# A change to a kernel

A Trainium2 kernel in raw Bass. Each change is traced through the code before it is run; then its result is given, and at the end why.

## The inputs

From the reference program:

~~~python
kernel_name = 'mk_adj_preln_d4_adj_r2_8a1602'
~~~

The reference program's inputs, by name, type and shape:

~~~text
x: float32 [64, 128, 256]
adj: float32 [128, 128]
L0_gnn_Wq: float32 [256, 256]
L0_gnn_Wk: float32 [256, 256]
L0_gnn_Wv: float32 [256, 256]
L1_gnn_Wq: float32 [256, 256]
L1_gnn_bq: float32 [256]
L1_gnn_Wk: float32 [256, 256]
L1_gnn_bk: float32 [256]
L1_gnn_Wv: float32 [256, 256]
L1_gnn_bv: float32 [256]
L1_gnn_Wo: float32 [256, 256]
L1_gnn_bo: float32 [256]
L2_gnn_W: float32 [256, 256]
L2_gnn_a: float32 [512, 1]
L2_gnn_beta: float32 [1]
L3_gnn_weight: float32 [256, 256]
L3_gnn_bias: float32 [256]
~~~

## The kernel

This version passes the check below.

~~~python
from contextlib import ExitStack
import concourse.bass as bass
from concourse import mybir
ALU = mybir.AluOpType
ACT = mybir.ActivationFunctionType
F32 = mybir.dt.float32
F32R = mybir.dt.float32r
AX_X = mybir.AxisListType.X
def four_layer_graph_kernel(nc, x, adj, L0_gnn_Wq, L0_gnn_Wk, L0_gnn_Wv,
                            L1_gnn_Wq, L1_gnn_bq, L1_gnn_Wk, L1_gnn_bk, L1_gnn_Wv, L1_gnn_bv,
                            L1_gnn_Wo, L1_gnn_bo, L2_gnn_W, L2_gnn_a, L2_gnn_beta,
                            L3_gnn_weight, L3_gnn_bias, out):
    B, N, D = x.shape
    P = 128
    GB = 4
    G = B // GB
    C = D // P
    GN = GB * N
    GD = GB * D
    H = 8
    HD = D // H
    R = P // HD
    PB = 2
    NP = B // PB
    EPS = 1e-05
    ALPHA = 0.2
    BIG = 1000000000.0
    TINY = 1e-30
    assert N == P and GN == 512 and C == 2 and R == 4
    ctx = ExitStack()
    with ctx:
        def sb(name, shape, dt=F32):
            return ctx.enter_context(nc.sbuf_tensor(name, shape, dt))
        def sem(name):
            return ctx.enter_context(nc.semaphore(name))
        ps = ctx.enter_context(nc.psum_tensor("ps", [P, 8, 512], F32))
        xs = sb("xs", [P, B * D])
        adj_n = sb("adj_n", [P, N])
        ident = sb("ident", [P, P])
        ones = sb("ones", [P, P])
        maskb = sb("maskb", [P, N])
        beta_i = sb("beta_i", [P, N])
        beta_c = sb("beta_c", [P, 1])
        deg = sb("deg", [P, 1])
        deg_pos = sb("deg_pos", [P, 1])
        deg_safe = sb("deg_safe", [P, 1])
        deg_pow = sb("deg_pow", [P, 1])
        dis = sb("dis", [P, 1])
        adj_s = sb("adj_s", [P, N])
        norm_adj_t = sb("norm_adj_t", [P, N])
        expo = sb("expo", [P, GB])
        eps_c = sb("eps_c", [P, GB])
        bo_row = sb("bo_row", [P, D])
        b3_row = sb("b3_row", [P, D])
        bq_c = sb("bq_c", [P, C])
        bqs_c = sb("bqs_c", [P, C])
        bk_c = sb("bk_c", [P, C])
        bv_c = sb("bv_c", [P, C])
        bv_rep = sb("bv_rep", [P, C, P])
        a_row = sb("a_row", [P, 2, D])
        wq0 = sb("wq0", [P, C, D])
        wk0 = sb("wk0", [P, C, D])
        wv0 = sb("wv0", [P, C, D])
        wstage = sb("wstage", [P, 4, C * D])
        w_o = sb("w_o", [P, C, D])
        w2x = sb("w2x", [P, C, D + 2])
        w2c = sb("w2c", [P, C, 2])
        w2junk = sb("w2junk", [P, D])
        w2rep = sb("w2rep", [P, C, P])
        m_hi, m_lo = sb("m_hi", [P, C, D], F32R), sb("m_lo", [P, C, D], F32R)
        v0_hi, v0_lo = sb("v0_hi", [P, C, D], F32R), sb("v0_lo", [P, C, D], F32R)
        q1_hi, q1_lo = sb("q1_hi", [P, C, D], F32R), sb("q1_lo", [P, C, D], F32R)
        k1_hi, k1_lo = sb("k1_hi", [P, C, D], F32R), sb("k1_lo", [P, C, D], F32R)
        v1_hi, v1_lo = sb("v1_hi", [P, C, D], F32R), sb("v1_lo", [P, C, D], F32R)
        o1_hi, o1_lo = sb("o1_hi", [P, C, D], F32R), sb("o1_lo", [P, C, D], F32R)
        w3_hi, w3_lo = sb("w3_hi", [P, C, D], F32R), sb("w3_lo", [P, C, D], F32R)
        w2_hi, w2_lo = sb("w2_hi", [P, C, D + 2], F32R), sb("w2_lo", [P, C, D + 2], F32R)
        s2_hi, s2_lo = sb("s2_hi", [P, C, P], F32R), sb("s2_lo", [P, C, P], F32R)
        st = sb("st", [P, GB, 6])
        st_seen = sb("st_seen", [P, 1])
        mv = sb("mv", [P, GB, 2])
        neg_mean = sb("neg_mean", [P, GB])
        veps = sb("veps", [P, GB])
        rstd = sb("rstd", [P, 2, GB])
        nmr = sb("nmr", [P, 2, GB])
        xn = sb("xn", [P, GB, D])
        h_t = sb("h_t", [P, C, GN])
        h_hi = sb("h_hi", [P, C, GN], F32R)
        h_lo = sb("h_lo", [P, C, GN], F32R)
        buf_a = sb("buf_a", [P, C, GN])
        buf_b = sb("buf_b", [P, C, GN])
        vals = sb("vals", [P, 2, GB, D])
        rel = sb("rel", [P, GN])
        rel2 = sb("rel2", [P, GN])
        nrm = sb("nrm", [P, GB])
        rnrm = sb("rnrm", [P, GB])
        sc = wstage[:].rearrange("p (b r) m -> p (b r m)", b=PB).rearrange(
            "p (b r f n) -> p b r f n", b=PB, r=R, f=C)
        mx = sb("mx", [P, PB, R * C])
        pr = sb("pr", [P, 2, PB, R, C, N])
        sums = sb("sums", [P, PB, R * C])
        rinv = sb("rinv", [P, PB, R * C])
        pr_t = sb("pr_t", [P, 2, R, N])
        o_hi = sb("o_hi", [P, C, PB * N], F32R)
        o_lo = sb("o_lo", [P, C, PB * N], F32R)
        s1 = sb("s1", [P, GB])
        e2 = sb("e2", [P, GB, N])
        p2 = sb("p2", [P, GB, N])
        p2_t = sb("p2_t", [P, GB, N])
        elu1 = [pr[:, 0, k].rearrange("p r f n -> p (r f n)") for k in range(2)]
        mx2 = sb("mx2", [P, GB])
        sum2 = sb("sum2", [P, GB])
        ri2 = sb("ri2", [P, GB])
        hn = [pr[:, 1, k].rearrange("p r f n -> p (r f n)").rearrange("p (b d) -> p b d", b=GB) for k in range(2)]
        a_hi = sb("a_hi", [P, 2, C, GN], F32R)
        a_lo = (h_hi, h_lo)
        v_hi, v_lo = [a_hi[:, k].rearrange("p c n -> p (c n)") for k in range(2)]
        rel_hi, rel_lo = [t[:].rearrange("p c n -> p (c n)") for t in (o_hi, o_lo)]
        A_BANK = (5, 2)
        sems = {}
        def S(name):
            if name not in sems:
                sems[name] = sem(name)
            return sems[name]
        w_in, w_in2, x_in, x_out = S("w_in"), S("w_in2"), S("x_in"), S("x_out")
        su_pool, su_dve, su_pe, su_hi, su_lo = S("su_pool"), S("su_dve"), S("su_pe"), S("su_hi"), S("su_lo")
        bn_done, stat_ready, veps_done = S("bn_done"), S("stat_ready"), S("veps_done")
        rstd_done, nmr_ready = S("rstd_done"), S("nmr_ready")
        xn_ready, turned, ht_ready, hi_ready, lo_ready = S("xn_ready"), S("turned"), S("ht_ready"), S("hi_ready"), S("lo_ready")
        def xg(g, b=0, nb=GB):
            return xs[:, bass.ds(g * GD + b * D, nb * D)]
        def bc(ap, reps):
            return ap.unsqueeze(1).broadcast_to([P, reps, N])
        def bcol(ap, cols):
            return ap.unsqueeze(2).broadcast_to([P, ap.shape[1], cols])
        def flat(ap):
            return ap.rearrange("p a n -> p (a n)")
        def f32(ap):
            return ap.bitcast(F32)
        def rows(w):
            return w.rearrange("(c p) f -> p c f", p=P)
        loads = [(wq0[:], rows(L0_gnn_Wq)), (wk0[:], rows(L0_gnn_Wk)), (wv0[:], rows(L0_gnn_Wv)), (adj_n[:], adj)]
        loads2 = [(t[:], v.rearrange("(c p) -> p c", p=P)) for t, v in
                  ((bq_c, L1_gnn_bq), (bk_c, L1_gnn_bk), (bv_c, L1_gnn_bv))]
        loads2 += [(t[:], v.partition_broadcast(P)) for t, v in
                   ((bo_row, L1_gnn_bo), (b3_row, L3_gnn_bias), (beta_c, L2_gnn_beta))]
        loads2 += [(w_o[:], rows(L1_gnn_Wo))]
        loads2 += [(wstage[:, i].rearrange("p (c f) -> p c f", c=C), rows(w))
                   for i, w in enumerate((L1_gnn_Wq, L1_gnn_Wk, L1_gnn_Wv, L3_gnn_weight))]
        loads2 += [(w2x[:, :, 0:D], rows(L2_gnn_W))]
        loads2 += [(a_row[:], L2_gnn_a.rearrange("(t f) o -> (o t) f", t=2).partition_broadcast(P))]
        staged = [(q1_hi, q1_lo), (k1_hi, k1_lo), (v1_hi, v1_lo), (w3_hi, w3_lo)]
        block = ctx.enter_context(nc.Block())
        @block.sync
        def _(sp):
            def load_x(g):
                sp.dma_start(xg(g).rearrange("p (b d) -> p b d", b=GB),
                             x[bass.ds(g * GB, GB)].rearrange("b n d -> n b d")).then_inc(x_in, 16)
            load_x(0)
            with nc.allow_non_contiguous_dma(reason="bias columns"):
                for dst, src in loads:
                    sp.dma_start(dst, src).then_inc(w_in, 16)
                sp.wait_ge(x_in, 16)
                load_x(1)
                for dst, src in loads2:
                    sp.dma_start(dst, src).then_inc(w_in2, 16)
            with sp.Fori(2, G) as g:
                sp.wait_ge(x_in, g * 16)
                load_x(g)
            with sp.Fori(0, G - 1) as g:
                sp.wait_ge(S("fin3"), g + 1)
                sp.dma_start(out[bass.ds(g * GB, GB)].rearrange("b n d -> n b d"),
                             xg(g).rearrange("p (b d) -> p b d", b=GB)).then_inc(x_out, 16)
            for i in range(2):
                sp.wait_ge(S("fin3"), G + i)
                sp.dma_start(out[bass.ds((G - 1) * GB + PB * i, PB)].rearrange("b n d -> n b d"),
                             xg(G - 1, PB * i, PB).rearrange("p (b d) -> p b d", b=PB)).then_inc(x_out, 16)
            sp.wait_ge(x_out, 16 * (G + 1))
        @block.tensor
        def _(pe):
            def proj_t(bank, w_hi, w_lo, part):
                h = h_hi if part == "hi" else h_lo
                for f in range(C):
                    for w in ((w_hi, w_lo) if part == "hi" else (w_hi,)):
                        for c in range(C):
                            m = pe.matmul(ps[:, bank + f, :], w[:, c, f * P:(f + 1) * P], h[:, c, :],
                                          start=(part == "hi" and w is w_hi and c == 0),
                                          stop=(part == "lo" and c == C - 1), skip_group_check=True)
                return m
            def proj_n(o, hs, cols, w_hi, w_lo):
                for i, (h, w) in enumerate(((hs[0], w_hi), (hs[0], w_lo), (hs[1], w_hi))):
                    for c in range(C):
                        m = pe.matmul(o, h[:, c, cols], w[:, c, :], start=(i == 0 and c == 0),
                                      stop=(i == 2 and c == C - 1), skip_group_check=True)
                return m
            def nodes(b):
                return slice(b * N, (b + 1) * N)
            def half_bank(bank, b):
                return ps[:, bank + b // 2, (b % 2) * D:(b % 2 + 1) * D]
            def turn(n, bank):
                pe.wait_ge(xn_ready, n + 1)
                for c in range(C):
                    for b in range(GB):
                        m = pe.transpose(ps[:, bank + c, nodes(b)], xn[:, b, c * P:(c + 1) * P], ident[:])
                m.then_inc(turned, 1)
            pe.wait_ge(su_pool, 1)
            pe.wait_ge(w_in, 16 * len(loads))
            for dc in range(C):
                for ec in range(C):
                    m = pe.matmul(ps[:, dc, 0:D], wq0[:, ec, dc * P:(dc + 1) * P], wk0[:, ec, :],
                                  start=(ec == 0), stop=(ec == C - 1))
            for dc in range(C):
                for ec in range(C):
                    m = pe.transpose(ps[:, 2 + dc, ec * P:(ec + 1) * P], wv0[:, ec, dc * P:(dc + 1) * P], ident[:])
            m.then_inc(su_pe, 1)
            turn(0, 5)
            pe.wait_ge(su_dve, 1)
            def l0(g, first):
                pe.wait_ge(hi_ready, g + 1)
                proj_t(0, m_hi, m_lo, "hi")
                pe.wait_ge(lo_ready, g + 1)
                proj_t(0, m_hi, m_lo, "lo").then_inc(S("g_done"), 1)
                if first:
                    pe.wait_ge(su_dve, 2)
                else:
                    pe.wait_ge(S("fin0"), g)
                v0(0)
                pe.wait_ge(S("gt_ready"), g + 1)
                for b in range(GB):
                    for c in range(C):
                        m = pe.matmul(ps[:, 4, nodes(b)], h_t[:, c, nodes(b)], buf_a[:, c, nodes(b)],
                                      start=(c == 0), stop=(c == C - 1))
                m.then_inc(S("rel_done"), 1)
                v0(1)
                turn(g + 1, 5)
                pe.wait_ge(S("rel_lo_ready"), g + 1)
                pe.wait_ge(S("v_lo_ready"), 2 * g + 1)
                apply_rel(0)
                pe.wait_ge(S("rel2_ready"), g + 1)
                for k in range(GB):
                    m = pe.matmul(ps[:, 7, k:k + 1], rel2[:, nodes(k)], ones[:, 0:1], start=True, stop=True)
                m.then_inc(S("nrm_done"), 1)
                pe.wait_ge(S("v_lo_ready"), 2 * g + 2)
                apply_rel(1).then_inc(S("out0_done"), 1)
            def v0(half):
                for b in (2 * half, 2 * half + 1):
                    m = proj_n(half_bank(2, b), (h_hi, h_lo), nodes(b), v0_hi, v0_lo)
                m.then_inc(S("v_done"), 1)
            def apply_rel(half):
                for b in (2 * half, 2 * half + 1):
                    cols = slice(b * D, (b + 1) * D)
                    for i, (r, v) in enumerate(((rel_hi, v_hi), (rel_hi, v_lo), (rel_lo, v_hi))):
                        m = pe.matmul(half_bank(2, b), r[:, nodes(b)], v[:, cols], start=(i == 0), stop=(i == 2),
                                      skip_group_check=True)
                return m
            l0(0, True)
            pe.wait_ge(S("nrm_ready"), 1)
            pe.wait_ge(su_dve, 3)
            pe.transpose(ps[:, 7, 0:N], adj_s[:], ident[:])
            for c in range(C):
                m = pe.matmul(ps[:, 7, D:2 * D], bv_rep[:, c, :], w_o[:, c, :], start=(c == 0), stop=(c == C - 1))
            m.then_inc(su_pe, 1)
            with pe.Fori(1, G) as g:
                l0(g, False)
            def project_qk(bank, w_hi, w_lo, name):
                for f in range(C):
                    cols = slice(f * P, (f + 1) * P)
                    for i, (w, h) in enumerate(((w_hi, h_hi), (w_lo, h_hi), (w_hi, h_lo))):
                        for c in range(C):
                            m = pe.matmul(ps[:, bank + f, :], w[:, c, cols], h[:, c, :], start=(i == 0 and c == 0),
                                          stop=(i == 2 and c == C - 1), skip_group_check=True)
                    m.then_inc(S(name), 1)
            def scores(g, half):
                if not half:
                    pe.wait_ge(S("q_ready"), C * g + C)
                    pe.wait_ge(S("k_ready"), C * g + 1)
                for b2 in range(PB):
                    for f in range(C):
                        for r in range(R):
                            if not half and b2 == 0 and f == 0 and r == 2 + C - 1:
                                pe.wait_ge(S("k_ready"), C * g + 2)
                            hd = slice(r * HD, (r + 1) * HD)
                            o = b2 * C * N + f * N
                            m = pe.matmul(ps[:, r, o:o + N], buf_a[hd, f, nodes(PB * half + b2)],
                                          buf_b[hd, f, nodes(PB * half + b2)], start=True, stop=True)
                m.then_inc(S("s_done"), 1)
            def attend(half, p, project):
                def turn_p(j):
                    b2, f = divmod(j, C)
                    pe.wait_ge(S("prob_ready"), 2 * p + b2 + 1)
                    if j >= 2:
                        pe.wait_ge(S("pt_ready"), 4 * p + j - 1)
                    for r in range(R):
                        m = pe.transpose(ps[:, 4 + f, nodes(r)], pr[:, half, b2, r, f, :], ident[:])
                    m.then_inc(S("pt_done"), 1)
                def apply_p(j):
                    b2, f = divmod(j, C)
                    pe.wait_ge(S("pt_ready"), 4 * p + j + 1)
                    if j == 0 and not (isinstance(p, int) and p == 0):
                        pe.wait_ge(S("o_lo_ready"), p)
                    o = f * PB * N + b2 * N
                    for r in range(R):
                        v_cols = slice(f * P + r * HD, f * P + (r + 1) * HD)
                        m = pe.matmul(ps[r * HD:(r + 1) * HD, 6, o:o + N], vals[:, 0, 2 * half + b2, v_cols],
                                      pr_t[:, j % 2, r, :], start=True, stop=True)
                    return m
                turn_p(0)
                turn_p(1)
                if project:
                    project_o(p - 1, 0)
                apply_p(0)
                turn_p(2)
                apply_p(1)
                turn_p(3)
                if project:
                    project_o(p - 1, 1)
                apply_p(2)
                apply_p(3).then_inc(S("pv_done"), 1)
            def project_o(p, b2):
                if b2 == 0:
                    pe.wait_ge(S("o_lo_ready"), p + 1)
                    if not (isinstance(p, int) and p == 0):
                        pe.wait_ge(S("fin1"), p)
                m = proj_n(half_bank(7, b2), (o_hi, o_lo), nodes(b2), o1_hi, o1_lo)
                if b2 == PB - 1:
                    m.then_inc(S("y_done"), 1)
            def v1():
                for b in range(GB):
                    m = proj_n(half_bank(4, b), (h_hi, h_lo), nodes(b), v1_hi, v1_lo)
                m.then_inc(S("v1_done"), 1)
            def l1(g, first):
                if not first:
                    pe.wait_ge(S("masked"), 4 * g)
                pe.wait_ge(hi_ready, g + G + 1)
                pe.wait_ge(lo_ready, g + G + 1)
                project_qk(0, q1_hi, q1_lo, "q_done")
                if first:
                    pe.wait_ge(S("fin0"), G)
                project_qk(2, k1_hi, k1_lo, "k_done")
                scores(g, 0)
                if not first:
                    attend(1, 2 * g - 1, True)
                if first:
                    v1()
                pe.wait_ge(S("masked"), 4 * g + 2)
                turn(g + G + 1, 0)
                if not first:
                    v1()
                pe.wait_ge(ht_ready, g + G + 2)
                scores(g, 1)
                pe.wait_ge(S("v1_ready"), g + 1)
                attend(0, 2 * g, not first)
            pe.wait_ge(su_lo, 1)
            l1(0, True)
            with pe.Fori(1, G) as g:
                l1(g, False)
            def sum_rows(g, first):
                pe.wait_ge(hi_ready, g + 2 * G + 1)
                if not first:
                    pe.wait_ge(S("e_ready"), g)
                for w in (s2_hi, s2_lo):
                    for c in range(C):
                        pe.matmul(ps[:, 4, :], w[:, c, :], h_hi[:, c, :], start=(w is s2_hi and c == 0), stop=False,
                                  skip_group_check=True)
                pe.wait_ge(lo_ready, g + 2 * G + 1)
                for c in range(C):
                    m = pe.matmul(ps[:, 4, :], s2_hi[:, c, :], h_lo[:, c, :], start=False, stop=(c == C - 1),
                                  skip_group_check=True)
                m.then_inc(S("s2_done"), 1)
            def project2(g, first, last):
                if not first:
                    pe.wait_ge(S("h_ready"), g)
                for b in (2, 3, 0, 1):
                    if b == 0 and not last:
                        turn(g + 2 * G + 1, 5)
                    if b == 0 and not (isinstance(g, int) and g < 2):
                        pe.wait_ge(S("ry_ready"), g - 1)
                    m = proj_n(ps[:, b, 0:D + 2], (h_hi, h_lo), nodes(b), w2_hi, w2_lo)
                m.then_inc(S("h_done"), 1)
            def turn_p2(g):
                pe.wait_ge(S("p2_ready"), g)
                for b in range(GB):
                    m = pe.transpose(ps[:, 7, nodes(b)], p2[:, b, :], ident[:])
                m.then_inc(S("p2_turned"), 1)
            def attend2(g, slot, last):
                pe.wait_ge(S("p2t_ready"), g)
                pe.wait_ge(S("h_ready"), g if last else g + 1)
                for b in range(GB):
                    m = pe.matmul(half_bank(0, b), p2_t[:, b, :], vals[:, slot, b, :], start=True, stop=True)
                m.then_inc(S("att_done"), 1)
            def l2(g, slot, first, last):
                sum_rows(g, first)
                project2(g, first, last)
                if not first:
                    turn_p2(g)
                    attend2(g, 1 - slot, False)
            pe.wait_ge(S("masked"), 2 * NP)
            pe.wait_ge(hi_ready, 2 * G + 1)
            pe.wait_ge(lo_ready, 2 * G + 1)
            project2(0, True, True)
            attend(1, NP - 1, True)
            sum_rows(0, True)
            for b2 in range(PB):
                project_o(NP - 1, b2)
            turn(2 * G + 1, 5)
            pe.wait_ge(S("fin1"), NP)
            l2(1, 0, False, False)
            with pe.Fori(0, (G - 4) // 2) as i:
                l2(2 * i + 2, 1, False, False)
                l2(2 * i + 3, 0, False, False)
            l2(G - 2, 1, False, False)
            l2(G - 1, 0, False, True)
            def gather(g, slot):
                pe.wait_ge(S("hn_ready"), g + 1)
                if not (isinstance(g, int) and g < 2):
                    pe.wait_ge(S("a_lo_ready"), g - 1)
                for b in range(GB):
                    for c in range(C):
                        m = pe.matmul(ps[:, A_BANK[slot] + c, nodes(b)], hn[slot][:, b, c * P:(c + 1) * P],
                                      norm_adj_t[:], start=True, stop=True)
                m.then_inc(S("a_done"), 1)
            def project3(g, slot, last=False):
                pe.wait_ge(S("a_lo_ready"), g + 1)
                if not (isinstance(g, int) and g == 0):
                    pe.wait_ge(S("fin3"), g)
                for b in range(GB):
                    m = proj_n(half_bank(0, b), (a_hi[:, slot], a_lo[slot]), nodes(b), w3_hi, w3_lo)
                    if b == GB - 1 or last and b == PB - 1:
                        m.then_inc(S("out3_done"), 1)
            gather(0, 0)
            pe.wait_ge(S("h_ready"), G)
            gather(1, 1)
            turn_p2(G)
            attend2(G, 0, True)
            pe.wait_ge(S("ry_ready"), G)
            project3(0, 0)
            with pe.Fori(0, (G - 2) // 2) as i:
                for k in range(2):
                    gather(2 * i + k + 2, k)
                    project3(2 * i + k + 1, 1 - k)
            project3(G - 1, 1, True)
        @block.vector
        def _(dve):
            def stats(n, g, ready, count):
                dve.wait_ge(ready, count)
                for b in range(GB):
                    i = dve.bn_stats(st[:, b, :], xg(g, b, 1))
                i.then_inc(bn_done, 1)
                if not (isinstance(n, int) and n == 0):
                    dve.wait_ge(nmr_ready, n)
                dve.wait_ge(bn_done, n + 1)
                dve.tensor_copy(st_seen[:], st[:, 0, 0:1])
                for b in range(GB):
                    i = dve.bn_aggr(mv[:, b, :], st[:, b, :])
                i.then_inc(S("mv_own"), 1)
                dve.wait_ge(S("mv_own"), n + 1)
                dve.tensor_scalar(neg_mean[:], mv[:, :, 0], -1.0, None, ALU.mult).then_inc(stat_ready, 1)
            def hi_part(n):
                dve.wait_ge(ht_ready, n + 1)
                dve.tensor_copy(h_hi[:], h_t[:]).then_inc(hi_ready, 1)
            def lo_part(n):
                dve.wait_ge(hi_ready, n + 1)
                dve.tensor_tensor(h_lo[:], h_t[:], f32(h_hi[:]), ALU.subtract).then_inc(lo_ready, 1)
            own = [0]
            def mine(i):
                own[0] += 1
                i.then_inc(S("su_own"), 1)
                dve.wait_ge(S("su_own"), own[0])
            def split(hi, lo, src):
                mine(dve.tensor_copy(hi, src))
                return dve.tensor_tensor(lo, src, f32(hi), ALU.subtract)
            stats(0, 0, x_in, 16)
            dve.wait_ge(w_in, 16 * len(loads))
            dve.tensor_reduce(deg[:], adj_n[:], AX_X, ALU.add).then_inc(S("deg_ready"), 1)
            dve.wait_ge(su_pe, 1)
            split(m_hi[:], m_lo[:], ps[:, 0:2, 0:D]).then_inc(su_dve, 1)
            hi_part(0)
            lo_part(0)
            split(v0_hi[:], v0_lo[:], ps[:, 2:4, 0:D]).then_inc(su_dve, 1)
            stats(1, 1, x_in, 32)
            dve.wait_ge(w_in2, 16 * len(loads2))
            dve.wait_ge(su_pool, 1)
            dve.tensor_scalar(maskb[:], adj_n[:], -1.0, BIG, ALU.add, ALU.mult)
            dve.tensor_scalar(beta_i[:], ident[:], beta_c[:, 0:1], None, ALU.mult)
            mine(dve.tensor_scalar(b3_row[:], b3_row[:], -1.0, None, ALU.add))
            dve.tensor_scalar(bqs_c[:], bq_c[:], float(HD) ** -0.5, None, ALU.mult)
            for c in range(C):
                dve.tensor_scalar(bv_rep[:, c, :], ones[:], bv_c[:, c:c + 1], None, ALU.mult)
            dve.wait_ge(S("dis_ready"), 1)
            mine(dve.tensor_scalar(deg_pos[:], deg[:], 0.0, None, ALU.is_gt))
            mine(dve.tensor_tensor(dis[:], deg_pow[:], deg_pos[:], ALU.mult))
            dve.tensor_scalar(adj_s[:], adj_n[:], dis[:, 0:1], None, ALU.mult).then_inc(su_dve, 1)
            def setup_adj():
                dve.wait_ge(su_pe, 2)
                dve.tensor_scalar(norm_adj_t[:], ps[:, 7, 0:N], dis[:, 0:1], None, ALU.mult)
                dve.tensor_tensor(bo_row[:], ps[:, 7, D:2 * D], bo_row[:], ALU.add).then_inc(su_dve, 1)
            def v_lo_part(g, half):
                cols = slice(2 * half * D, 2 * (half + 1) * D)
                dve.wait_ge(S("v_hi_ready"), 2 * g + half + 1)
                dve.tensor_tensor(v_lo[:, cols], ps[:, 2 + half, :], f32(v_hi[:, cols]), ALU.subtract)\
                   .then_inc(S("v_lo_ready"), 1)
            def l0(g, stats_args, between=None):
                if not between:
                    stats(g + 2, *stats_args)
                v_lo_part(g, 0)
                dve.wait_ge(S("rel_done"), g + 1)
                dve.tensor_tensor(rel[:].rearrange("p (b n) -> p b n", b=GB),
                                  ps[:, 4, :].rearrange("p (b n) -> p b n", b=GB),
                                  bc(adj_n[:], GB), ALU.mult).then_inc(S("rel_ready"), 1)
                dve.wait_ge(S("rel_hi_ready"), g + 1)
                dve.tensor_tensor(rel_lo, rel[:], f32(rel_hi), ALU.subtract).then_inc(S("rel_lo_ready"), 1)
                v_lo_part(g, 1)
                hi_part(g + 1)
                dve.wait_ge(S("nrm_done"), g + 1)
                dve.tensor_copy(nrm[:], ps[:, 7, 0:GB]).then_inc(S("nrm_ready"), 1)
                lo_part(g + 1)
                if between:
                    stats(g + 2, *stats_args)
                    between()
                dve.wait_ge(S("out0_done"), g + 1)
                dve.wait_ge(S("rnrm_ready"), g + 1)
                for b in range(GB):
                    i = dve.scalar_tensor_tensor(xg(g, b, 1), ps[:, 2 + b // 2, (b % 2) * D:(b % 2 + 1) * D],
                                                 rnrm[:, b:b + 1], xg(g, b, 1), ALU.mult, ALU.add)
                i.then_inc(S("fin0"), 1)
            l0(0, (2, x_in, 48), setup_adj)
            with dve.Fori(1, G - 2) as g:
                l0(g, (g + 2, x_in, g * 16 + 48))
            l0(G - 2, (0, S("fin0"), 1))
            l0(G - 1, (1, S("fin0"), 2))
            for c in range(C):
                for t in range(2):
                    mine(dve.tensor_tensor(w2junk[:], w2x[:, c, 0:D], a_row[:, t, :], ALU.mult))
                    mine(dve.tensor_reduce(w2c[:, c, t:t + 1], w2junk[:], AX_X, ALU.add))
            for c in range(C):
                dve.tensor_copy(w2x[:, c, D:D + 2], w2c[:, c, 0:1].broadcast_to([P, 2]))
                mine(dve.tensor_scalar(w2rep[:, c, :], ones[:], w2c[:, c, 1:2], None, ALU.mult))
            split(w2_hi[:], w2_lo[:], w2x[:])
            split(s2_hi[:], s2_lo[:], w2rep[:])
            def mask_max(g, half):
                p = 2 * g + half
                dve.wait_ge(S("s_done"), p + 1)
                for b2 in range(PB):
                    if not (isinstance(g, int) and p < 1):
                        dve.wait_ge(S("shifted"), 2 * p + b2 - 1)
                    dve.tensor_tensor(sc[:, b2], ps[:, 0:R, b2 * C * N:(b2 + 1) * C * N].rearrange(
                        "p r (f n) -> p r f n", f=C),
                        maskb[:].unsqueeze(1).unsqueeze(1).broadcast_to([P, R, C, N]), ALU.add)\
                       .then_inc(S("masked"), 1)
                    dve.wait_ge(S("masked"), 2 * p + b2 + 1)
                    dve.tensor_reduce(mx[:, b2, :], sc[:, b2].rearrange("p r f n -> p (r f) n"), AX_X,
                                      ALU.max).then_inc(S("max_ready"), 1)
            def sum_probs(p, half, b2):
                dve.wait_ge(S("exp_ready"), 2 * p + b2 + 1)
                dve.tensor_reduce(sums[:, b2], pr[:, half, b2].rearrange("p r f n -> p (r f) n"), AX_X, ALU.add)\
                   .then_inc(S("sums_own"), 1)
                dve.wait_ge(S("sums_own"), 2 * p + b2 + 1)
                if not (isinstance(p, int) and p == 0):
                    dve.wait_ge(S("prob_ready"), 2 * p + b2 - 1)
                dve.reciprocal(rinv[:, b2], sums[:, b2]).then_inc(S("rinv_ready"), 1)
            def o_lo_part(p):
                dve.wait_ge(S("o_hi_ready"), p + 1)
                dve.tensor_tensor(flat(o_lo[:]), ps[:, 6, :], f32(flat(o_hi[:])), ALU.subtract)\
                   .then_inc(S("o_lo_ready"), 1)
            def add1(g, half, p):
                dve.wait_ge(S("y_done"), p + 1)
                dve.wait_ge(S("bias1"), g + 1)
                dve.tensor_tensor(xg(g, PB * half, PB), ps[:, 7, :], xg(g, PB * half, PB), ALU.add)\
                   .then_inc(S("fin1"), 1)
            def l1(g, first, stats_args):
                mask_max(g, 0)
                if not first:
                    add1(g - 1, 0, 2 * g - 2)
                sum_probs(2 * g, 0, 0)
                if not first:
                    o_lo_part(2 * g - 1)
                sum_probs(2 * g, 0, 1)
                stats(g + G + 2, *stats_args)
                mask_max(g, 1)
                if not first:
                    add1(g - 1, 1, 2 * g - 1)
                sum_probs(2 * g + 1, 1, 0)
                o_lo_part(2 * g)
                sum_probs(2 * g + 1, 1, 1)
            l1(0, True, (2, S("fin0"), G))
            with dve.Fori(1, G - 2) as g:
                l1(g, False, (g + 2, S("fin0"), G))
            l1(G - 2, False, (0, S("fin1"), 2))
            l1(G - 1, False, (1, S("fin1"), 4))
            stats(2 * G + 2, 2, S("fin1"), 2 * 3)
            add1(G - 1, 0, NP - 2)
            o_lo_part(NP - 1)
            add1(G - 1, 1, NP - 1)
            def l2(g, slot, first, last, stats_args):
                dve.wait_ge(S("s2_done"), g + 1)
                dve.wait_ge(S("s1_ready"), g + 1)
                if not first:
                    dve.wait_ge(S("shifted2"), g)
                dve.tensor_tensor(e2[:], ps[:, 4, :].rearrange("p (b n) -> p b n", b=GB), bcol(s1[:], N),
                                  ALU.add).then_inc(S("e_ready"), 1)
                if not first:
                    p2t_part(g)
                dve.wait_ge(S("e_ready"), g + 1)
                dve.scalar_tensor_tensor(e2[:], e2[:], ALPHA, e2[:], ALU.mult, ALU.max).then_inc(S("lr_ready"), 1)
                if not last:
                    dve.wait_ge(hi_ready, g + 2 * G + 2)
                    dve.scalar_tensor_tensor(flat(h_lo[:]), flat(ps[:, 5:7, :]), 0.0, f32(flat(h_hi[:])), ALU.max,
                                             ALU.subtract).then_inc(lo_ready, 1)
                dve.wait_ge(S("masked2"), g + 1)
                dve.tensor_reduce(mx2[:], e2[:], AX_X, ALU.max).then_inc(S("max2_ready"), 1)
                stats(g + 2 * G + 3, *stats_args)
                dve.wait_ge(S("exp2_ready"), g + 1)
                dve.tensor_reduce(sum2[:], p2[:], AX_X, ALU.add).then_inc(S("sum2_own"), 1)
                dve.wait_ge(S("sum2_own"), g + 1)
                dve.reciprocal(ri2[:], sum2[:]).then_inc(S("ri2_ready"), 1)
                if not first:
                    elu_part(g, slot)
            def p2t_part(g):
                dve.wait_ge(S("p2_turned"), g)
                dve.tensor_tensor(p2_t[:], ps[:, 7, :].rearrange("p (b n) -> p b n", b=GB), bc(beta_i[:], GB),
                                  ALU.add).then_inc(S("p2t_ready"), 1)
            def elu_part(g, slot):
                dve.wait_ge(S("ry_ready"), g)
                if not (isinstance(g, int) and g < 3):
                    dve.wait_ge(S("fin2"), g - 2)
                dve.scalar_tensor_tensor(elu1[slot], flat(buf_b[:]), 1.0, flat(buf_a[:]), ALU.min, ALU.add)\
                   .then_inc(S("elu_ready"), 1)
            l2(0, 0, True, False, (3, S("fin1"), NP))
            l2(1, 1, False, False, (4, S("fin1"), NP))
            with dve.Fori(0, (G - 6) // 2) as i:
                for k in range(2):
                    l2(2 * i + k + 2, k, False, False, (2 * i + k + 5, S("fin1"), NP))
            l2(G - 4, 0, False, False, (G - 1, S("fin1"), NP))
            l2(G - 3, 1, False, False, (0, S("fin2"), 1))
            l2(G - 2, 0, False, False, (1, S("fin2"), 2))
            l2(G - 1, 1, False, True, (2, S("fin2"), 3))
            def lo3(g, slot):
                dve.wait_ge(S("a_hi_ready"), g + 1)
                dve.tensor_tensor(a_lo[slot][:], ps[:, A_BANK[slot]:A_BANK[slot] + C, :], f32(a_hi[:, slot]),
                                  ALU.subtract).then_inc(S("a_lo_ready"), 1)
            def add3(g):
                dve.wait_ge(S("out3_done"), g + 1)
                dve.wait_ge(S("bias3"), g + 1)
                dve.tensor_tensor(xg(g), flat(ps[:, 0:2, :]), xg(g), ALU.add).then_inc(S("fin3"), 1)
            def l3(g, slot, ahead):
                add3(g - 1)
                if ahead:
                    stats(g + 3 * G + 4, g + 4, S("fin2"), g + 5)
                lo3(g + 1, slot)
            lo3(0, 0)
            p2t_part(G)
            lo3(1, 1)
            stats(3 * G + 3, 3, S("fin2"), 4)
            elu_part(G, 0)
            stats(3 * G + 4, 4, S("fin2"), 5)
            with dve.Fori(0, (G - 6) // 2) as i:
                for k in range(2):
                    l3(2 * i + k + 1, k, True)
            for g in range(G - 5, G - 1):
                l3(g, (g + 1) % 2, g == G - 5)
            add3(G - 2)
            dve.wait_ge(S("bias3"), G)
            for i in range(2):
                dve.wait_ge(S("out3_done"), G + i)
                dve.tensor_tensor(xg(G - 1, PB * i, PB), ps[:, i, :], xg(G - 1, PB * i, PB), ALU.add)\
                   .then_inc(S("fin3"), 1)
        @block.scalar
        def _(act):
            def normalise(n, g):
                act.wait_ge(nmr_ready, n + 1)
                if not (isinstance(n, int) and n == 0):
                    act.wait_ge(turned, n)
                for b in range(GB):
                    i = act.activation(xn[:, b, :], xg(g, b, 1), ACT.Identity, bias=nmr[:, 0, b:b + 1],
                                       scale=rstd[:, 0, b:b + 1])
                i.then_inc(xn_ready, 1)
            def h_part(n, bank):
                act.wait_ge(turned, n + 1)
                act.activation(h_t[:], ps[:, bank:bank + 2, :], ACT.Relu).then_inc(ht_ready, 1)
            def hi_part(n):
                act.wait_ge(ht_ready, n + 1)
                act.activation(h_hi[:], h_t[:], ACT.Copy).then_inc(hi_ready, 1)
            normalise(0, 0)
            h_part(0, 5)
            def v_hi_part(g, half):
                act.wait_ge(S("v_done"), 2 * g + half + 1)
                act.activation(v_hi[:, 2 * half * D:2 * (half + 1) * D], ps[:, 2 + half, :], ACT.Copy)\
                   .then_inc(S("v_hi_ready"), 1)
            def l0(g, nxt):
                first = isinstance(g, int) and g == 0
                if not first:
                    normalise(g + 1, nxt)
                act.wait_ge(S("g_done"), g + 1)
                act.activation(buf_a[:], ps[:, 0:2, :], ACT.Copy).then_inc(S("gt_ready"), 1)
                v_hi_part(g, 0)
                if first:
                    normalise(g + 1, nxt)
                act.wait_ge(S("rel_ready"), g + 1)
                act.activation(rel_hi, rel[:], ACT.Copy).then_inc(S("rel_hi_ready"), 1)
                v_hi_part(g, 1)
                act.activation(rel2[:], rel[:], ACT.Square).then_inc(S("rel2_ready"), 1)
                h_part(g + 1, 5)
            l0(0, 1)
            act.wait_ge(w_in2, 16 * len(loads2))
            for i, (hi, lo) in enumerate(staged):
                act.activation(flat(hi[:]), wstage[:, i], ACT.Copy)
            act.activation(o1_hi[:], w_o[:], ACT.Copy).then_inc(su_hi, 1)
            with act.Fori(1, G - 1) as g:
                l0(g, g + 1)
            l0(G - 1, 0)
            def take_turned(p, j):
                act.wait_ge(S("pt_done"), 4 * p + j + 1)
                act.activation(flat(pr_t[:, j % 2]), ps[:, 4 + j % C, :], ACT.Copy).then_inc(S("pt_ready"), 1)
            def exponent(p, half, b2):
                act.wait_ge(S("shifted"), 2 * p + b2 + 1)
                t = pr[:, half, b2].rearrange("p r f n -> p (r f n)")
                act.activation(t, t, ACT.Exp).then_inc(S("exp_ready"), 1)
            def o_hi_part(p):
                act.wait_ge(S("pv_done"), p + 1)
                if not (isinstance(p, int) and p == 0):
                    act.wait_ge(S("y_done"), p)
                act.activation(flat(o_hi[:]), ps[:, 6, :], ACT.Copy).then_inc(S("o_hi_ready"), 1)
            def take_q(g, f):
                act.wait_ge(S("q_done"), C * g + f + 1)
                act.activation(buf_a[:, f, :], ps[:, f, :], ACT.Identity, bias=bqs_c[:, f:f + 1],
                               scale=float(HD) ** -0.5).then_inc(S("q_ready"), 1)
            def l1(g, first, nxt):
                take_q(g, 1)
                for f in range(C):
                    act.wait_ge(S("k_done"), C * g + f + 1)
                    act.activation(buf_b[:, f, :], ps[:, 2 + f, :], ACT.Identity, bias=bk_c[:, f:f + 1])\
                       .then_inc(S("k_ready"), 1)
                normalise(g + G + 1, nxt)
                if not first:
                    for j in range(PB * C):
                        take_turned(2 * g - 1, j)
                if first:
                    h_part(g + G + 1, 0)
                exponent(2 * g, 0, 0)
                if not first:
                    o_hi_part(2 * g - 1)
                    h_part(g + G + 1, 0)
                exponent(2 * g, 0, 1)
                act.wait_ge(S("v1_done"), g + 1)
                act.activation(flat(vals[:, 0]), flat(ps[:, 4:6, :]), ACT.Copy).then_inc(S("v1_ready"), 1)
                hi_part(g + G + 1)
                for j in range(PB * C):
                    take_turned(2 * g, j)
                exponent(2 * g + 1, 1, 0)
                o_hi_part(2 * g)
                if not (isinstance(g, int) and g == G - 1):
                    take_q(g + 1, 0)
                exponent(2 * g + 1, 1, 1)
            act.wait_ge(su_dve, 3)
            take_q(0, 0)
            l1(0, True, 1)
            with act.Fori(1, G - 1) as g:
                l1(g, False, g + 1)
            l1(G - 1, False, 0)
            def natural(g, slot):
                act.wait_ge(nmr_ready, g + 3 * G + 1)
                if not (isinstance(g, int) and g < 2):
                    act.wait_ge(S("a_done"), g - 1)
                for b in range(GB):
                    i = act.activation(hn[slot][:, b, :], xg(g, b, 1), ACT.Relu, bias=nmr[:, slot, b:b + 1],
                                       scale=rstd[:, slot, b:b + 1])
                i.then_inc(S("hn_ready"), 1)
            def output2(g, first):
                act.wait_ge(S("att_done"), g)
                if not first:
                    act.wait_ge(S("elu_ready"), g - 1)
                act.activation(buf_b[:], ps[:, 0:2, :], ACT.Exp).then_inc(S("ey_done"), 1)
                act.activation(buf_a[:], ps[:, 0:2, :], ACT.Relu).then_inc(S("ry_ready"), 1)
            def take_h(g, slot, first):
                act.wait_ge(S("h_done"), g + 1)
                if not first:
                    act.wait_ge(S("e_ready"), g)
                act.activation(s1[:], ps[:, 0:GB, D], ACT.Copy).then_inc(S("s1_ready"), 1)
                act.activation(vals[:, slot], ps[:, 0:GB, 0:D], ACT.Copy).then_inc(S("h_ready"), 1)
            def l2(g, slot, last, nxt):
                if not (isinstance(g, int) and g == 0):
                    take_h(g, slot, False)
                if not last:
                    act.wait_ge(turned, g + 2 * G + 2)
                    act.activation(h_hi[:], ps[:, 5:7, :], ACT.Relu).then_inc(hi_ready, 1)
                if nxt is not None:
                    normalise(g + 2 * G + 2, nxt)
                if last:
                    natural(1, 1)
                if not (isinstance(g, int) and g == 0):
                    output2(g, isinstance(g, int) and g == 1)
                act.wait_ge(S("shifted2"), g + 1)
                act.activation(p2[:], p2[:], ACT.Exp).then_inc(S("exp2_ready"), 1)
            take_h(0, 1, True)
            for j in range(PB * C):
                take_turned(NP - 1, j)
            o_hi_part(NP - 1)
            normalise(2 * G + 1, 1)
            l2(0, 1, False, 2)
            l2(1, 0, False, 3)
            with act.Fori(0, (G - 4) // 2) as i:
                l2(2 * i + 2, 1, False, 2 * i + 4)
                l2(2 * i + 3, 0, False, 2 * i + 5)
            l2(G - 2, 1, False, None)
            natural(0, 0)
            l2(G - 1, 0, True, None)
            def hi3(g, slot):
                act.wait_ge(S("a_done"), g + 1)
                act.activation(a_hi[:, slot], ps[:, A_BANK[slot]:A_BANK[slot] + C, :], ACT.Copy)\
                   .then_inc(S("a_hi_ready"), 1)
            hi3(0, 0)
            hi3(1, 1)
            output2(G, False)
            natural(2, 0)
            with act.Fori(0, (G - 4) // 2) as i:
                for k in range(2):
                    natural(2 * i + k + 3, 1 - k)
                    hi3(2 * i + k + 2, k)
            natural(G - 1, 1)
            hi3(G - 2, 0)
            hi3(G - 1, 1)
        @block.gpsimd
        def _(pool):
            def rstd_part(n, last_used, count, slot=0):
                pool.wait_ge(stat_ready, n + 1)
                pool.tensor_tensor(veps[:], mv[:, :, 1], eps_c[:], ALU.add).then_inc(veps_done, 1)
                if last_used is not None:
                    pool.wait_ge(last_used, count)
                pool.wait_ge(veps_done, n + 1)
                pool.tensor_tensor(rstd[:, slot], veps[:], expo[:], ALU.pow).then_inc(rstd_done, 1)
                pool.wait_ge(rstd_done, n + 1)
                pool.tensor_tensor(nmr[:, slot], neg_mean[:], rstd[:, slot], ALU.mult).then_inc(nmr_ready, 1)
            def lo_part(n):
                pool.wait_ge(hi_ready, n + 1)
                pool.tensor_tensor(h_lo[:], h_t[:], f32(h_hi[:]), ALU.subtract).then_inc(lo_ready, 1)
            def add_row(g, row, name):
                v = xg(g).rearrange("p (b d) -> p b d", b=GB)
                pool.tensor_tensor(v, v, row[:].unsqueeze(1).broadcast_to([P, GB, D]), ALU.add).then_inc(S(name), 1)
            pool.memset(expo[:], -0.5)
            pool.memset(eps_c[:], EPS)
            pool.memset(ones[:], 1.0)
            pool.memset(ident[:], 0.0).then_inc(S("su_zero"), 1)
            pool.wait_ge(S("su_zero"), 1)
            pool.affine_select(out=ident[:], in_=ident[:], compare_op=ALU.not_equal, fill=1.0, base=0,
                               pattern=[[-1, P]], channel_multiplier=1).then_inc(su_pool, 1)
            pool.wait_ge(su_pool, 1)
            rstd_part(0, None, 0)
            pool.wait_ge(S("deg_ready"), 1)
            pool.tensor_scalar(deg_safe[:], deg[:], TINY, None, ALU.max).then_inc(S("dis_own"), 1)
            rstd_part(1, xn_ready, 1)
            pool.wait_ge(S("dis_own"), 1)
            pool.tensor_tensor(deg_pow[:], deg_safe[:], expo[:, 0:1], ALU.pow).then_inc(S("dis_ready"), 1)
            def l0(g):
                rstd_part(g + 2, xn_ready, g + 2)
                pool.wait_ge(S("nrm_ready"), g + 1)
                pool.tensor_tensor(rnrm[:], nrm[:], expo[:], ALU.pow).then_inc(S("rnrm_ready"), 1)
            l0(0)
            pool.wait_ge(su_hi, 1)
            for i, (hi, lo) in enumerate(staged):
                pool.tensor_tensor(flat(lo[:]), wstage[:, i], f32(flat(hi[:])), ALU.subtract)
            pool.tensor_tensor(o1_lo[:], w_o[:], f32(o1_hi[:]), ALU.subtract).then_inc(su_lo, 1)
            with pool.Fori(1, G) as g:
                l0(g)
            def shift_scores(g, half, b2):
                p = 2 * g + half
                pool.wait_ge(S("max_ready"), 2 * p + b2 + 1)
                if not (isinstance(g, int) and p < 2):
                    pool.wait_ge(S("pt_done"), 4 * p - 4)
                pool.tensor_tensor(pr[:, half, b2].rearrange("p r f n -> p (r f) n"),
                                   sc[:, b2].rearrange("p r f n -> p (r f) n"), bcol(mx[:, b2, :], N),
                                   ALU.subtract).then_inc(S("shifted"), 1)
            def scale_probs(p, half, b2):
                pool.wait_ge(S("rinv_ready"), 2 * p + b2 + 1)
                t = pr[:, half, b2].rearrange("p r f n -> p (r f) n")
                pool.tensor_tensor(t, t, bcol(rinv[:, b2, :], N), ALU.mult).then_inc(S("prob_ready"), 1)
            def l1(g):
                for half in range(2):
                    for b2 in range(PB):
                        shift_scores(g, half, b2)
                    last = isinstance(g, int) and g == G - 1
                    if half and not last:
                        rstd_part(g + G + 2, xn_ready, g + G + 2)
                    for b2 in range(PB):
                        scale_probs(2 * g + half, half, b2)
                    if half and last:
                        rstd_part(g + G + 2, xn_ready, g + G + 2)
                    if not half:
                        lo_part(g + G + 1)
                pool.wait_ge(S("fin0"), g + 1)
                add_row(g, bo_row, "bias1")
            pool.wait_ge(su_dve, 4)
            l1(0)
            with pool.Fori(1, G - 1) as g:
                l1(g)
            l1(G - 1)
            def add2(g, slot):
                pool.wait_ge(S("elu_ready"), g)
                pool.tensor_tensor(xg(g - 1), elu1[slot], xg(g - 1), ALU.add).then_inc(S("fin2"), 1)
            def scale2(g):
                pool.wait_ge(S("ri2_ready"), g + 1)
                pool.tensor_tensor(p2[:], p2[:], bcol(ri2[:], N), ALU.mult).then_inc(S("p2_ready"), 1)
            def l2(g, slot):
                pool.wait_ge(S("lr_ready"), g + 1)
                pool.tensor_tensor(e2[:], e2[:], bc(adj_n[:], GB), ALU.mult).then_inc(S("masked2"), 1)
                pool.wait_ge(S("max2_ready"), g + 1)
                if not (isinstance(g, int) and g == 0):
                    pool.wait_ge(S("p2_turned"), g)
                pool.tensor_tensor(p2[:], e2[:], bcol(mx2[:], N), ALU.subtract).then_inc(S("shifted2"), 1)
                if not (isinstance(g, int) and g < 2):
                    add2(g - 1, 1 - slot)
                scale2(g)
                if not (isinstance(g, int) and g > G - 3):
                    rstd_part(g + 2 * G + 3, xn_ready, g + 2 * G + 3)
            rstd_part(2 * G + 2, xn_ready, 2 * G + 2)
            l2(0, 0)
            l2(1, 1)
            with pool.Fori(0, (G - 4) // 2) as i:
                for k in range(2):
                    l2(2 * i + k + 2, k)
            l2(G - 2, 0)
            rstd_part(3 * G + 1, None, 0, 1)
            l2(G - 1, 1)
            rstd_part(3 * G + 2, S("hn_ready"), 1, 0)
            add2(G - 1, 1)
            add_row(0, b3_row, "bias3")
            rstd_part(3 * G + 3, S("hn_ready"), 2, 1)
            add2(G, 0)
            add_row(1, b3_row, "bias3")
            with pool.Fori(0, (G - 4) // 2) as i:
                for k in range(2):
                    rstd_part(2 * i + k + 3 * G + 4, S("hn_ready"), 2 * i + k + 3, k)
                    add_row(2 * i + k + 2, b3_row, "bias3")
            pool.wait_ge(S("hn_ready"), G)
            add_row(G - 2, b3_row, "bias3")
            add_row(G - 1, b3_row, "bias3")
_INS = ['x', 'adj', 'L0_gnn_Wq', 'L0_gnn_Wk', 'L0_gnn_Wv', 'L1_gnn_Wq', 'L1_gnn_bq', 'L1_gnn_Wk', 'L1_gnn_bk',
        'L1_gnn_Wv', 'L1_gnn_bv', 'L1_gnn_Wo', 'L1_gnn_bo', 'L2_gnn_W', 'L2_gnn_a', 'L2_gnn_beta',
        'L3_gnn_weight', 'L3_gnn_bias']
_OUTS = [((64, 128, 256), 'float32')]
def kernel(**inputs):
    import numpy as _np
    import concourse.bacc as _bacc
    from concourse import mybir as _mybir
    from concourse.bass_utils import run_bass_kernel_spmd as _run
    nc = _bacc.Bacc("TRN2", target_bir_lowering=False, num_devices=1)
    arrays, args = {}, []
    for name in _INS:
        a = _np.ascontiguousarray(inputs[name])
        arrays[f"in_{name}_dram"] = a
        args.append(nc.dram_tensor(f"in_{name}_dram", a.shape, _mybir.dt.from_np(a.dtype), kind="ExternalInput").ap())
    for i, (shape, dtype) in enumerate(_OUTS):
        dt = _mybir.dt.from_np(_np.dtype(dtype))
        args.append(nc.dram_tensor(f"out_{i}_dram", shape, dt, kind="ExternalOutput").ap())
    four_layer_graph_kernel(nc, *args)
    r = _run(nc, [arrays], core_ids=[0])
    got = tuple(r.results[0][f"out_{i}_dram"] for i in range(len(_OUTS)))
    return got[0]
~~~

## The check

Each version is built for the chip and then run in the instruction-level simulator with its race detector on. The run must end, and the outputs must be finite and agree with the reference within bounds. A version can fail by a data race, a semaphore race, a deadlock, NaN or inf, wrong values, a read of memory that it has not written, or a refusal by the build. The simulator fills memory that was never written with NaN and refuses most reads of bytes that still belong to an earlier tile.

## Change 1, to the kernel above

~~~diff
--- before.py
+++ after.py
@@ -515,7 +515,6 @@
                 dve.tensor_copy(nrm[:], ps[:, 7, 0:GB]).then_inc(S("nrm_ready"), 1)
                 lo_part(g + 1)
                 if between:
-                    stats(g + 2, *stats_args)
                     between()
                 dve.wait_ge(S("out0_done"), g + 1)
                 dve.wait_ge(S("rnrm_ready"), g + 1)
@@ -523,6 +522,8 @@
                     i = dve.scalar_tensor_tensor(xg(g, b, 1), ps[:, 2 + b // 2, (b % 2) * D:(b % 2 + 1) * D],
                                                  rnrm[:, b:b + 1], xg(g, b, 1), ALU.mult, ALU.add)
                 i.then_inc(S("fin0"), 1)
+                if between:
+                    stats(g + 2, *stats_args)
             l0(0, (2, x_in, 48), setup_adj)
             with dve.Fori(1, G - 2) as g:
                 l0(g, (g + 2, x_in, g * 16 + 48))
~~~

### Trace

1. One helper is touched, the VectorE `l0`, in two hunks.
   - Hunk 1, under `if between:` after `lo_part(g + 1)`: removes `stats(g + 2, *stats_args)` and leaves `between()`.
   - Hunk 2, after `i.then_inc(S("fin0"), 1)`: adds `if between: stats(g + 2, *stats_args)`.
   - Touched are `st`, `mv`, `neg_mean`, `st_seen`, `xs` group 2, and semaphores `bn_done`, `mv_own`, `stat_ready`. No shape, bank or index changes.

2. Which calls are affected? Only `l0(0, (2, x_in, 48), setup_adj)` passes `between`. The calls for g = 1..15 (G = 64/4 = 16) take `if not between: stats(...)` at the top, unchanged. So only n = 2 moves: it now follows `setup_adj`, the waits on `out0_done` and `rnrm_ready`, and the four `scalar_tensor_tensor` instructions.

3. Are the semaphore totals still in order? `stats(0)` and `stats(1)` precede, `stats(2)` follows at the end of `l0(0)`, and `l0(1)` opens with `stats(3)`. Waits such as `bn_done >= 3` and `mv_own >= 3` keep their sequence. The counts agree.

4. Does `setup_adj` need anything from `stats(2)`? It waits for `su_pe >= 2`. PE posts that after `l0(0, True)`, `nrm_ready >= 1` and `su_dve >= 3`. VectorE posts `nrm_ready` at the `nrm` copy, before this point, and `su_dve` is 3 after `adj_s`. Within PE's `l0(0)`, `turn(1, 5)` waits `xn_ready >= 2`. ACT's `normalise(1, 1)` needs `nmr_ready >= 2`, which comes from `stats(1)` and GpSimd's `rstd_part(1, xn_ready, 1)`. None of these involves n = 2, so `setup_adj` completes and `su_dve` reaches 4.

5. Are the operands of `setup_adj` safe earlier? PE writes bank 7 columns 0:N only after `nrm_ready`, hence after the `nrm` read of columns 0:4. VectorE reads bank 7 after `su_pe >= 2`. PE's next bank 7 write is the norm matmul of `l0(1)`, past its wait `fin0 >= 1`. `dis` was ordered by `mine`. This closes at the `su_pe` and `fin0` waits.

6. Can VectorE pass the next waits? `out0_done >= 1` comes from PE's `apply_rel(1)` in `l0(0)`. That needs `v_lo_ready >= 2`, `rel2_ready >= 1`, `rel_lo_ready >= 1`, all posted by work earlier on VectorE or by ACT. It is met.

7. The next line is `dve.wait_ge(S("rnrm_ready"), g + 1)`, needing 1. Who posts it? Only GpSimd's `l0`: `rstd_part(g + 2, xn_ready, g + 2)`, then `pool.wait_ge(S("nrm_ready"), g + 1)`, then the `rnrm` power with `.then_inc(S("rnrm_ready"), 1)`. At g = 0 the first call is `rstd_part(2, xn_ready, 2)`, whose first line is `pool.wait_ge(stat_ready, n + 1)`, that is `stat_ready >= 3`.

8. What is `stat_ready` then? Its only increment is on the `neg_mean` multiply at the end of VectorE `stats`. Calls 0 and 1 have run, so it holds 2. The third increment belongs to `stats(2)`, which now stands after the `rnrm_ready` wait in the same VectorE stream. Could GpSimd reach the `rnrm` instruction by another route? Its queue has `l0(0)` straight after `dis_ready`, with a blocking wait in front. No other instruction posts `rnrm_ready`.

9. The cycle is complete: VectorE holds at `rnrm_ready >= 1` with value 0, GpSimd holds at `stat_ready >= 3` with value 2, and each needs an instruction behind the other's wait. Before the change `stats(2)` came ahead of the `rnrm_ready` wait, and for g >= 1 it still heads the body.

10. What do the others do? PE goes on to `l0(1)`. `hi_ready` and `lo_ready` are 2, so it projects, then stops at `fin0 >= 1`. ACT enters `l0(1)` and `normalise(2, 2)` waits `nmr_ready >= 3`, never posted. SP can load all of x, then stops at `fin3 >= 1`. The loads write groups 2..15, which no blocked engine is accessing.

11. Might a race show up before the stop? PE's `proj_t` for g = 1 writes banks 0 and 1. ACT's `buf_a` read of them posts `gt_ready`, which PE had awaited in `l0(0)`. The moved `bn_stats` and `mv` writes never run. No new unordered pair appears in the instructions that do execute.

12. Weighing: the VectorE–GpSimd cycle is met on every schedule during the first layer-0 trip, before any output is written. The forecast is that the run stops there for ever.

Verdict before the run: it deadlocks (chance of passing: 2 in 100).

### Result

The version deadlocked.

~~~text
DeadlockException: Deadlock detected!
simulate(): machine quiescent with 49 timeline(s) still parked — deadlock:
  core 0 I-1384: parked on SemWait { wait: SyncWait { sync_type: semaphore, id: 166, ant_name: Some("rnrm_ready"), wait_mode: sem_ge_imm, wait_value: Some(1), wait_reg: None }, receive_overhead_ns: 7 }
  core 0 I-249: parked on SemWait { wait: SyncWait { sync_type: semaphore, id: 130, ant_name: Some("fin0"), wait_mode: sem_ge_reg, wait_value: None, wait_reg: Some("PE_PE___fori_227_i_snap_230") }, receive_overhead_ns: 29 }
[cut]
~~~

## Trying a fix

Step 9 found this fault: I-1384 is VectorE parked on `rnrm_ready` >= 1, and I-249 is PE on `fin0`, a follower. GpSimd's `l0` must post `rnrm_ready` before it waits for `stat_ready` >= 3; restoring the VectorE order would undo the change.

~~~diff
--- before.py
+++ after.py
@@ -853,7 +853,7 @@
             pool.tensor_tensor(deg_pow[:], deg_safe[:], expo[:, 0:1], ALU.pow).then_inc(S("dis_ready"), 1)
             def l0(g):
-                rstd_part(g + 2, xn_ready, g + 2)
                 pool.wait_ge(S("nrm_ready"), g + 1)
                 pool.tensor_tensor(rnrm[:], nrm[:], expo[:], ALU.pow).then_inc(S("rnrm_ready"), 1)
+                rstd_part(g + 2, xn_ready, g + 2)
             l0(0)
             pool.wait_ge(su_hi, 1)
~~~

`rnrm` needs only `nrm_ready`, so VectorE reaches `fin0` and then `stats(2)`, which feeds `rstd_part(2)`. The swap also affects later trips: trip g needs `nmr_ready` >= g + 2, already posted by trip g - 1. Rewriting `rnrm` stays ordered behind `fin0` through PE's norm matmul and `nrm_ready`. No count or storage changes. A hidden ordering reliance is the small remaining risk. Chance of passing: 94 in 100.

The patched version passed the check.

The run confirms that the swapped order ends, with no race and with values in bounds; the patched version was not run on a chip. It cures the cycle and keeps the moved `stats(2)`. It also changes trips 1 to 15, where the cycle was absent: there `rstd_part` now stands behind the `nrm_ready` wait. Limiting the swap to g = 0 inside GpSimd's `l0` would keep the old order in those trips.

## Why change 1 failed

The rule comes from the code: a wait blocks what follows it on its engine, so two engines stop for ever when each needs a post that stands behind the other's wait. In the first passing kernel the GpSimd lines had the same order. What protected them was VectorE's `stats(g + 2, *stats_args)`, which ran before its `rnrm_ready` wait. A chip would hang too (not run); the Trainium skill's page on debugging hangs names unsatisfiable semaphore waits as a cause.

The trace in hindsight. The forecast before the change was right. Steps 7 to 9 decided it, and recounted, they hold. Step 10's PE stop at `fin0 >= 1` is borne out by the second parked line; its stops for ACT and SP are not in the printed part of the message but follow from `nmr_ready >= 3` and `fin3 >= 1`. Step 4's claim that `setup_adj` completes is supported by the parked `rnrm_ready` wait, which comes after it on VectorE. The patched version passed with `stats(2)` still in its moved place, which bears out that GpSimd's order closed the cycle.

To carry over. When a producer is moved past a wait on its own engine, follow that wait to the engine that posts it and check whether a blocking wait ahead of the post needs the moved producer, directly or through further engines. Do this separately for a peeled first trip whose order differs from the loop's.
